# A change to a kernel

A Trainium2 kernel in raw Bass. Each change is traced through the code before it is run; then its result is given, and at the end why.

## The inputs

From the reference program:

~~~python
kernel_name = 'mk_gnn_preln_d1_gnn_r32_8099e9'
~~~

The reference program's inputs, by name, type and shape:

~~~text
x: float32 [50000, 128]
src: int32 [50000]
dst: int32 [50000]
edge_attr_128: float32 [50000, 128]
edge_type_8: int32 [50000]
L0_gnn_weight: float32 [2, 8, 128, 128]
L0_gnn_root: float32 [2, 128, 128]
L0_gnn_bias: float32 [2, 128]
L0_gnn_bn_gamma: float32 [2, 128]
L0_gnn_bn_beta: float32 [2, 128]
~~~

## The kernel

This version passes the check below. Parts that the changes do not touch are left out, as marked.

~~~python
import math
import concourse.bass as bass
from concourse import mybir
from contextlib import ExitStack
P = 128
FP32 = mybir.dt.float32
I32 = mybir.dt.int32
U32 = mybir.dt.uint32
BF16 = mybir.dt.bfloat16
ALU = mybir.AluOpType
ACT = mybir.ActivationFunctionType
BN_EPS = 1e-5
LN_EPS = 1e-5
def wait(eng, sem, value):
    if value > 0:
        eng.wait_ge(sem, value)
# ... lines 17 to 27 left out
def gnn_kernel(nc, x, src, dst, edge_attr, edge_type, weight, root, bias, gamma, beta, out):
    N, D = x.shape
    E = src.shape[0]
    L, R = weight.shape[0], weight.shape[1]
    assert D == P and edge_attr.shape == (E, D) and L == 2
    CW = 8
    F = -(-N // (P * CW)) * CW
    FE = F
    NC = F // CW
# ... lines 37 to 46 left out
    H = 4
    W4 = H * D
# ... lines 49 to 51 left out
    NG = -(-NT // H)
    FULLB = NT // P
    assert NB == FULLB + 1 and T * (P * FULLB) + T < E
    REST = NT - FULLB * P
    ENDW = E - (T * (NT - 1) - 1)
    HB, XB, SM, OB = 20, 4, 3, 4
    LEAD, LAST_LEAD = (20, 9), 7
    SLOTS = 4
# ... lines 60 to 66 stand in the diff
    KEPT = 38
    EARLY = [c for c in range(NC) if c not in HELD]
    NE = 2 * len(EARLY)
    ES = 7
    RI = 2 * SLOTS
    ROWS = [[c for c in range(NC) if c not in (HELD, OWN_FIRST)[l]] for l in range(2)]
    NR = [len(ROWS[l]) for l in range(2)]
    def own_half(g):
        k = (g - 6) // 2
        return k if g >= 6 and g % 2 == 0 and k < 2 * len(OWN_FIRST) else None
    assert 6 + 2 * 2 * len(OWN_FIRST) <= NG
    WITH_HALF = sorted(list(range(3, NG - 1, 2)) + list(range(26, 26 + 2 * (NE - 48), 2)))
    assert len(WITH_HALF) == NE and WITH_HALF[-1] < NG - 1
    def early_half(g):
        return WITH_HALF.index(g) if g in WITH_HALF else None
    ARENA = KEPT * CW * D
    def tiles(g):
        return [s * NG + g for s in range(H) if s * NG + g < NT]
    ORDER = [(g, t) for g in range(NG) for t in tiles(g)]
    assert sorted(t for g, t in ORDER) == list(range(NT)) and tiles(0) == [s * NG for s in range(H)]
    def sums_done(l, g):
        return l * NT + sum(len(tiles(k)) for k in range(g + 1))
    ctx = ExitStack()
    with ctx:
# ... lines 91 to 102 left out
        arena = sb("arena", [P, ARENA])
        chunk_mem = sb("chunk_mem", [P, 2 * SLOTS * CW * D])
        used = {"arena": 0, "chunk": 0}
        def part(which, mem, shape, dt=FP32):
            n = math.prod(shape[1:])
            flat = mem[:, used[which]:used[which] + n]
            used[which] += n
            if dt != FP32:
                flat = flat.bitcast(dt)
            if len(shape) == 3:
                flat = flat.rearrange("p (a b) -> p a b", a=shape[1])
            if len(shape) == 4:
                flat = flat.rearrange("p (a b c) -> p a b c", a=shape[1], b=shape[2])
            return flat
# ... lines 117 to 120 left out
        ident = sb("ident", [P, P])
# ... lines 122 to 125 left out
        root_sb = sb("root_sb", [P, L * D])
# ... lines 127 to 132 left out
        J = H - 1
# ... lines 134 to 165 left out
        through = sb("through", [P, 2])
# ... lines 167 to 172 left out
        mk_mem = early([P, MK * (R - 1) * W4])
# ... lines 174 to 194 left out
        xb = early([P, XB, H, D])
        MT = 4
        mt = early([P, MT, W4])
# ... lines 198 to 203 left out
        sm = early([P, SM, W4])
        yb = early([P, 2, H, D])
        ob = early([P, OB, H, D])
        hb_from = used["arena"]
        hb = early([P, HB, H, D])
        assert flags_from + R * FE <= used["arena"]
        eh_more = early([P, ES - SLOTS, H, D])
        tm_inv = ob[:, OB - 1, :, :]
        assert flags_from + R * FE <= used["arena"] - NB * P and NB == H
# ... lines 213 to 223 left out
        ht = sb("ht", [P, 2, CW * D])
# ... lines 225 to 235 left out
        dev_b = sb("dev_b", [P, 1])
        kept = arena[:, 0:KEPT * CW * D].rearrange("p (k n) -> p k n", k=KEPT)
        assert used["arena"] <= ARENA and used["chunk"] <= 2 * SLOTS * CW * D, used
        def words(a):
            return arena[:, a:a + CW * D]
# ... lines 241 to 253 stand in the diff
        YLATE = 19
        YI = 6
        y_from = hb_from - YI * CW * D
        assert XLATE % SLOTS == 0 and y_from >= YLATE * CW * D and hb_from >= 25 * CW * D
        HELD_SLOTS = [k for k in range(NG - HB, NG) if k % HB % 2 == 0 and k % HB + 1 < HB][:len(HELD)]
        assert len(HELD_SLOTS) == len(HELD)
        def place(l, c):
            return ROWS[l].index(c) % SLOTS
        def late(c):
            return ROWS[1].index(c) >= XLATE
        def rows_at(l, c):
            if l == 0 and c in HELD:
                k = HELD_SLOTS[HELD.index(c)] % HB
# ... lines 267 to 273 left out
        def acc_at(l, c):
            if l == 1:
                if c < YLATE:
                    return words(y_from + c % YI * CW * D).rearrange("p (c d) -> p c d", d=D)
                return ac[:, (c - YLATE) % SLOTS, :, :]
            s = c % RI
            if s < SLOTS:
                return ac[:, s, :, :]
            return mk_mem[:, (s - SLOTS) * CW * D:(s - SLOTS + 1) * CW * D].rearrange("p (c d) -> p c d", d=D)
        def flat_chunk(mem, s):
            return mem[:, s, :, :].rearrange("p c d -> p (c d)")
        def sums_at(c):
            k = c - KEPT
            if k < 0:
                return kept[:, c, :]
            if k < SPILLED + 2:
                return spare[:, k % 2, :]
            if c < NC - SLOTS:
                return flat_chunk(xc, place(1, c + 2))
            return flat_chunk(ac, (c - YLATE) % SLOTS)
        def spilled(c):
            return 0 <= c - KEPT < SPILLED
        def sums_last(c):
            return kept[:, c - KEPT, :] if spilled(c) else sums_at(c)
        XS = SLOTS + 1
        def x_last(c):
# ... lines 300 to 304 left out
            return ht[:, s - 2, :].rearrange("p (c d) -> p c d", d=D)
        assert SPILLED <= SLOTS
        def pb(name):
            return ctx.enter_context(nc.psum_tensor(name, [P, W4], FP32))
        ps_t = [pb("ps_t0"), pb("ps_t1")]
        ps_y = [pb("ps_y0"), pb("ps_y1")]
# ... lines 311 to 318 stand in the diff
        consts = sem("consts")
        blank = sem("blank")
        src_in = sem("src_in")
        tm_in = sem("tm_in")
# ... lines 323 to 371 left out
        join_ready = sem("join_ready")
# ... lines 373 to 379 left out
        first_ps = sem("first_ps")
        first_ready = sem("first_ready")
        ac_in = [sem(f"ac_in{s}") for s in range(RI)]
        held_added = sem("held_added")
# ... lines 384 to 392 left out
        hT_ready = sem("hT_ready")
        own_ps = sem("own_ps")
        sum_ready = sem("sum_ready")
        rows_out = [sem(f"rows_out{s}") for s in range(RI)]
        sT_ps = sem("sT_ps")
        stat_read = sem("stat_read")
        keep_ready = sem("keep_ready")
# ... lines 400 to 425 left out
        def half_rows(k):
            return EARLY[k // 2] * CR + (k % 2) * H
        def rows_of(g):
            return len(tiles(g)) if early_half(g) is None else 2 * H
        def late_chunks(c):
            return sum(1 for k in range(c) if k not in EARLY)
        def rows_count(l, c):
            before = ROWS[0] if l == 1 else ROWS[0][:ROWS[0].index(c) + 1]
            n = sum(16 if k in EARLY else 16 * len(row_parts(k)) for k in before if place(0, k) == place(l, c))
            return n if l == 0 else n + 16 * (ROWS[1].index(c) // SLOTS + 1)
        def turned_count(l, c):
            if l == 0:
                return c + 1
            return NC + sum(1 for k in ROWS[1] if k <= c)
# ... lines 440 to 443 left out
        def got_count(gg):
            return 16 * sum(len(tiles(k % NG)) for k in range(gg + 1) if hb_slot(k) == hb_slot(gg))
        def tiles_done(gg, ring):
            return sum(len(tiles(k % NG)) for k in range(gg % ring, gg + 1, ring))
        def out_count(c):
            s = c % SLOTS
            return 16 * (len(range(s, NC, RI)) + sum(len(row_parts(k)) for k in range(s, c + 1, SLOTS)))
        def y_in(c):
            return ac_in[c % YI] if c < YLATE else late_in[(c - YLATE) % SLOTS]
        def y_count(c):
            if c >= YLATE:
                return 16 * (len(range((c - YLATE) % SLOTS, NE, ES)) + (c - YLATE) // SLOTS + 1)
            return 16 * (len(range(c % YI, NC, RI)) + c // YI + 1)
        def all_stored(eng):
            for s in range(RI):
                eng.wait_ge(rows_out[s], 16 * len(range(s, NC, RI)))
# ... lines 460 to 467 left out
        def xb_count(gg):
            return 16 * sum(len(xb_parts(k % NG)) for k in range(gg % XB, gg + 1, XB))
        @block.sync
        def _(sp):
# ... lines 472 to 493 left out
            def edge_rows(g, l):
                gg = l * NG + g
                wait(sp, t_ready, gg - XB + 1)
# ... lines 497 to 507 left out
            def half_out(k):
                sp.wait_ge(eh_ready, k + 1)
                sp.dma_start(bass.AP(hn_tab.tensor, half_rows(k) * D, [[CW * D, P], [1, H * D]]),
                             eh_at(k).rearrange("p c d -> p (c d)")).then_inc(eh_out[k % ES], 16)
            for l in range(L):
                for n in range(NG):
# ... lines 514 to 516 left out
                    if l == 0 and k is not None:
                        wait(sp, eh_out[k % ES], 16 * (k // ES))
                        sp.dma_start(eh_at(k), bass.AP(x.tensor, half_rows(k) * D, [[CW * D, P], [1, H * D]])
# ... lines 520 to 526 left out
                    for i, c in enumerate(HELD):
# ... lines 528 to 530 left out
                    if l == 1 and n % 4 == 2 and n // 4 < len(OWN_FIRST):
# ... lines 532 to 535 left out
                            sp.wait_ge(ownT_ps, 2 * (i - 1))
                        table_dma(sp, own_at(i).rearrange("p (c d) -> p c d", d=D), h1_tab, OWN_FIRST[i], own_in[i % 2], True)
                def node_rows(k):
                    c = ROWS[l][k]
                    s = place(l, c)
# ... lines 541 to 547 stand in the diff
                if l == 0:
                    for g in range(NG - 4, NG):
                        if early_half(g) is not None:
                            half_out(early_half(g))
                    for s in range(ES):
                        sp.wait_ge(eh_out[s], 16 * len(range(s, NE, ES)))
                for k in range(SLOTS):
                    node_rows(k)
                sp.wait_ge(joined, 16 * (l + 1))
                for c in range(NC):
# ... lines 558 to 565 stand in the diff
                        table_dma(sp, acc_at(0, c), acc[0], c, ac_in[c % RI], True)
                    else:
# ... lines 568 to 577 stand in the diff
                    sp.wait_ge(own_ps, 2 * turned_count(1, NC - 1))
                if SLOTS <= c < SLOTS + SPILLED:
                    sp.wait_ge(f_out[c % SLOTS], out_count(c - SLOTS))
                elif c >= SLOTS + SPILLED:
                    sp.wait_ge(fT_ps, 2 * (c - SLOTS + 1))
# ... lines 583 to 588 left out
            for s in range(SLOTS):
                last = max(k for k in range(NC) if k % SLOTS == s)
                sp.wait_ge(f_out[s], out_count(last))
        @block.gpsimd
        def _(pool):
            own = Chain(pool, pool_own)
            gp = nc.gpsimd
            own.link(gp.memset(ident[:, :], 0.0))
            gp.affine_select(out=ident[:, :], in_=ident[:, :], compare_op=ALU.not_equal, fill=1.0, base=0,
                             pattern=[[-1, P]], channel_multiplier=1).then_inc(consts, 1)
            own.link(gp.memset(rank_w[:, :], float(2 * P + 1)))
            gp.affine_select(out=rank_w[:, :], in_=rank_w[:, :], compare_op=ALU.is_gt, fill=1.0, base=0,
                             pattern=[[-1, P]], channel_multiplier=1).then_inc(consts, 1)
            gp.iota(spare_i[:, :, :], pattern=[[P * P, NB], [1, P]], base=SPARE_ROW, channel_multiplier=P).then_inc(consts, 1)
            gp.iota(places_i[:, :], pattern=[[-1, P]], base=P, channel_multiplier=0).then_inc(consts, 1)
            gp.iota(iota_i[:, :], pattern=[[1, P]], base=0, channel_multiplier=0).then_inc(consts, 1)
            gp.iota(pidx_i[:, :], pattern=[[0, 1]], base=0, channel_multiplier=1).then_inc(consts, 1)
# ... lines 606 to 614 left out
            def scatter(g, t, l, add):
# ... lines 616 to 620 left out
                how = {"compute_op": ALU.add, "bounds_check": N - 1, "oob_is_err": False} if add else {}
                pool.indirect_dma_start(out=acc[l], out_offset=at(idx_t[:, t:t + 1]), in_=ob[:, gg % OB, t // NG, :],
                                        in_offset=None, **how).then_inc(scat_out[gg % OB], 16)
            def scatter_alone(g, t, l):
# ... lines 625 to 628 left out
                elif gg > 0:
                    pool.wait_ge(scat_out[(gg - 1) % OB], 16 * tiles_done(gg - 1, OB))
                scatter(g, t, l, True)
            def gathers_before(n, l):
                first, least = LEAD[l] * H, LAST_LEAD * H
                return min(NT, first + n * (NT - first) // (NT - least))
            def join_streams(l):
                for s in range(OB):
                    last = max(k for k in range((l + 1) * NG) if k % OB == s)
                    pool.wait_ge(scat_out[s], 16 * tiles_done(last, OB))
                pool.wait_ge(join_at_ready, 1)
                pool.wait_ge(join_ready, l + 1)
                pool.indirect_dma_start(out=acc[l], out_offset=at(join_at[:, 0:1]), in_=join_sum[:, :], in_offset=None,
                                        bounds_check=N - 1, oob_is_err=False, compute_op=ALU.add).then_inc(joined, 16)
# ... lines 643 to 645 left out
            def layers(put):
                for l in range(L):
# ... lines 648 to 655 left out
                    for n, (g, t) in enumerate(ORDER):
# ... lines 657 to 662 left out
            with pool.If(unsorted > 0):
                pool.wait_ge(cidx_ready, 1)
                pool.wait_ge(counts_zero, 16 * CZ)
                for j in range(FE):
                    wait(pool, counted, 16 * j)
                    pool.indirect_dma_start(out=key_count, out_offset=at(add_i[:, j:j + 1]), in_=in_tile[:, j:j + 1],
                                            in_offset=None, compute_op=ALU.add).then_inc(counted, 16)
                pool.wait_ge(counted, 16 * FE)
                for j in range(FE):
                    pool.indirect_dma_start(out=total[:, j:j + 1], out_offset=None, in_=key_count,
                                            in_offset=at(key_i[:, j:j + 1])).then_inc(cnt_got, 16)
# ... lines 674 to 684 stand in the diff
            own = Chain(dve, dve_own)
            v.memset(tm_src[:, :, :], 0).then_inc(blank, 1)
            v.memset(tm_type[:, :, :], 0)
            v.memset(tm_dst[:, FULLB, :], PADDST)
            v.memset(tm_dst[0:1, 0, 0:1], -1)
# ... lines 690 to 702 left out
            own.link(v.tensor_scalar(back[:, :], iota_f[:, :], -1.0, float(P - 1), ALU.mult, ALU.add))
            dve.wait_ge(cols_ps, 1)
            v.tensor_copy(src_t[:, :], ps_t[0][:, :]).then_inc(src_ready, 1)
# ... lines 706 to 714 left out
            own.mark(v.tensor_scalar(agree[:, :, :], keep[:, :, :], -1.0, 1.0, ALU.mult, ALU.add))
# ... lines 716 to 720 left out
            turned = slice(None, None, -1)
            own.link(v.tensor_tensor_scan(slot[:, :, :].rearrange("p b e -> p (b e)")[:, turned],
                                          agree[:, :, :].rearrange("p b e -> p (b e)")[:, turned],
                                          kill[:, :, :].rearrange("p b e -> p (b e)")[:, turned], 0.0, ALU.mult, ALU.add))
            own.link(v.tensor_tensor(kill[:, :, :], dstf[:, :, 0:P], spare_row[:, :, :], ALU.subtract))
            own.link(v.tensor_tensor(keep[:, :, :], kill[:, :, :], keep[:, :, :], ALU.mult))
            own.mark(v.tensor_tensor(kill[:, :, turned], keep[:, :, :], spare_row[:, :, :], ALU.add))
            own.link(v.memset(agree[:, :, :], BIG))
            own.link(v.tensor_tensor(goes_on[:, :].unsqueeze(2), dstf[:, :, T:P], dstf[:, :, P:P + 1], ALU.is_equal))
            own.link(v.scalar_tensor_tensor(goes_on[:, :].unsqueeze(2), dstf[:, :, T:P], -BIG, goes_on[:, :].unsqueeze(2),
                                            ALU.add, ALU.mult))
            own.link(v.tensor_scalar(agree[:, :, 0:1], goes_on[:, :].unsqueeze(2), BIG, None, ALU.add))
            dve.sem_inc(cols_ready, 1)
            dve.wait_ge(cols_ps, 2)
            own.link(v.tensor_copy(dst_t[:, :], ps_t[1][:, :]))
            dve.wait_ge(flag_ps, 1)
            v.tensor_scalar(flag_i[:, :], ps_s[0][0:1, 0:1], 0.5, None, ALU.is_gt).then_inc(flag_ready, 1)
            dve.wait_ge(cols_ps, 3)
            v.tensor_copy(ikey_t[:, :], ps_o[0][:, :])
            own.link(v.tensor_copy(idx_t[:, :], ps_y[0][:, :]))
            own.link(v.tensor_copy(join_row[:, :], ps_o[1][0:1, NG - 1:J * NG:NG]))
            v.tensor_copy(ident_b[:, :], ident[:, :])
# ... lines 743 to 752 left out
            ways = ((as_prev[:, :], slice(None)), (as_next[:, :], slice(None, None, -1)))
            def scan(to, same, add, initial, way):
                return v.tensor_tensor_scan(to[:, way], same[:, way], add[:, way], initial, ALU.mult, ALU.add)
# ... lines 756 to 758 left out
            own.mark(scan(reach[0][:, 0:FE - 1], as_next[:, 0:FE - 1], zcol[:, 0:FE - 1], 1.0, slice(None, None, -1)))
            own.link(scan(reach[1][:, 1:FE], as_prev[:, 1:FE], zcol[:, 1:FE], 1.0, slice(None)))
            own.mark(v.tensor_tensor(through[:, 0:1], as_prev[:, 0:1], reach[0][:, 0:1], ALU.mult))
            own.mark(v.tensor_tensor(through[:, 1:2], as_next[:, FE - 1:FE], reach[1][:, FE - 1:FE], ALU.mult))
            for r in range(R):
                for w, to in enumerate((is_type[:, r, :], both[r])):
                    own.mark(v.scalar_tensor_tensor(to, type_f[:, :], float(r), reach[w], ALU.is_equal, ALU.mult,
# ... lines 766 to 772 left out
            own.link(v.tensor_copy(row_in[:, :, :].rearrange("r k p -> r (k p)"), ps_y[1][0:R, :]))
            own.mark(scan(row_carry[:, 0, 1:P + 1], row_in[:, 2, :], row_in[:, 0, :], 0.0, slice(None)))
            own.link(scan(row_carry[:, 1, 0:P], row_in[:, 3, :], row_in[:, 1, :], 0.0, slice(None, None, -1)))
            dve.sem_inc(carries_ready, 1)
            dve.wait_ge(carries_ps, 1)
            own.link(v.tensor_copy(carry_in[:, :, :].rearrange("p w r -> p (w r)"), ps_s[1][:, 0:2 * R]))
            counts = ((run[:, :], key[:, :]), (tmp[:, :], in_tile[:, :]))
            scanned, added = {}, {}
            for r in range(R + 2):
                if r < R:
                    for w, (same, way) in enumerate(ways):
# ... lines 784 to 787 left out
                if 0 <= r - 1 < R:
                    dve.wait_ge(dve_own, scanned[r - 1])
                    own.mark(v.tensor_tensor(both[r - 1], counts[(r - 1) % 2][0], counts[(r - 1) % 2][1], ALU.add))
# ... lines 791 to 795 left out
            own.link(v.tensor_scalar(total[:, :], ps_o[1][:, 0:FE], -1.0, None, ALU.add))
            dve.wait_ge(flag_ready, 1)
            unsorted = dve.value_load(flag_i[0:1, 0:1], min_val=0, max_val=1)
            with dve.If(unsorted > 0):
                slow = Chain(dve, dve_slow)
                slow.link(v.scalar_tensor_tensor(key[:, :], type_f[:, :], float(NROWS), dst_f, ALU.mult, ALU.add))
                slow.link(v.tensor_copy(key_i[:, :], key[:, :]))
                dve.sem_inc(keys_ready, 1)
                def over_equal(col, weights, how, val, n):
                    dve.wait_ge(keyb_ps, n + 1)
                    slow.link(v.tensor_scalar(same_key[:, :], ps_t[n % 2][:, 0:D], col, None, ALU.is_equal))
# ... lines 807 to 820 left out
                slow.link(v.tensor_scalar(firsts, ikey_t[:, :], pidx[:, 0:1], float(P), ALU.add, ALU.is_equal))
                slow.link(v.scalar_tensor_tensor(firsts, dst_t[:, :], -BIG, firsts, ALU.add, ALU.mult))
                slow.link(v.tensor_scalar(idx_t[:, :], firsts, BIG, None, ALU.add))
                slow.link(v.tensor_scalar(ikey_t[:, :], ikey_t[:, :], -1.0, float(P), ALU.mult, ALU.add))
# ... lines 825 to 830 left out
            def counts_in():
                dve.wait_ge(inv_ps, 1)
                own.link(v.tensor_copy(inv_t[:, :], ps_t[1][:, :]))
# ... lines 834 to 839 left out
            def flat(ap):
                return ap.rearrange("p c d -> p (c d)")
            def group_stats(g):
# ... lines 843 to 847 left out
                if k is not None:
                    dve.wait_ge(eh_in[k % ES], 16 * (k // ES + 1))
                    for j in range(H):
                        own.mark(v.bn_stats(st6[:, H + j, :], eh_at(k)[:, j, :]))
# ... lines 852 to 856 left out
                v.tensor_scalar(ve[:, 0:w], mv[:, 0:w, 1], LN_EPS, None, ALU.add).then_inc(ve_ready, 1)
            def group_scales(g):
                w = rows_of(g)
                wait(dve, h_ready, g - 1)
# ... lines 861 to 864 left out
            def edge_sum(g, l):
# ... lines 866 to 869 left out
                if l == 0:
                    dve.wait_ge(h_ready, g + 1)
                    dve.wait_ge(xb_in[gg % XB], xb_count(gg))
                    v.tensor_tensor(flat(h4), flat(h4), flat(x4), ALU.add).then_inc(t_ready, 1)
                else:
                    dve.wait_ge(got[hb_slot(gg)], got_count(gg))
                    own.link(v.tensor_tensor(h4, h4, bn_b[:, 0, :].unsqueeze(1).to_broadcast([P, w, D]), ALU.mult))
                    own.link(v.tensor_tensor(h4, h4, bn_b[:, 1, :].unsqueeze(1).to_broadcast([P, w, D]), ALU.add))
                    dve.wait_ge(xb_in[gg % XB], xb_count(gg))
                    v.scalar_tensor_tensor(flat(h4), flat(h4), 0.0, flat(x4), ALU.max, ALU.add).then_inc(t_ready, 1)
            def by_type(g, l):
# ... lines 881 to 885 left out
                wait(dve, y_ps, gg - MKS[l] + 1)
# ... lines 887 to 890 left out
            def same_node(g, l):
# ... lines 892 to 895 left out
                for t in tiles(g):
                    c = slice(t // NG * D, (t // NG + 1) * D)
# ... lines 898 to 900 left out
            def join_plan():
                own.link(v.tensor_tensor(join_same[:, :], join_row[:, 0:J - 1], join_row[:, 1:J], ALU.is_equal))
                own.mark(v.scalar_tensor_tensor(join_to[:, 0:J - 1], join_same[:, :], BIG, join_row[:, 0:J - 1], ALU.mult, ALU.add))
# ... lines 904 to 910 left out
            def join_rows():
                dve.wait_ge(join_to_ps, 1)
                v.tensor_copy(join_at[:, :], ps_t[1][0:J, 0:1]).then_inc(join_at_ready, 1)
            for l in range(L):
# ... lines 915 to 931 left out
                def row_stats(c):
                    dve.wait_ge(held_in, 16 * sum(len(row_parts(k)) for k in HELD))
# ... lines 934 to 939 left out
                    v.tensor_scalar(ve[:, :], mv[:, :, 1], LN_EPS, None, ALU.add).then_inc(nve_ready, 1)
                def row_scales(c):
                    u = late_chunks(c)
                    wait(dve, nh_ready, u - 1)
# ... lines 944 to 959 stand in the diff
                        if l == 0:
# ... lines 961 to 967 stand in the diff
                if l == 0:
                    for c in range(-3, NC + 2):
                        if c + 2 in HELD:
                            row_scales(c + 2)
                        if c + 3 in HELD:
                            row_stats(c + 3)
                        if 0 <= c - 1 < NC:
                            add_own(c - 1)
# ... lines 976 to 986 stand in the diff
                v.tensor_scalar(bsd[:, :], bmv[:, 1:2], BN_EPS, None, ALU.add).then_inc(bn_var, 1)
                own.link(v.tensor_tensor(mean_b[:, :], bmv[:, 0:1], vec[:, 3 * l:3 * l + 1], ALU.add))
                own.link(v.tensor_tensor(dev_b[:, :], vec[:, 3 * l:3 * l + 1], mean_b[:, :], ALU.subtract))
                dve.wait_ge(bn_sd, l + 1)
                own.link(v.reciprocal(brs[:, :], bsq[:, :]))
                own.link(v.tensor_tensor(bn_col[:, l, 0:1], brs[:, :], vec[:, 3 * l + 1:3 * l + 2], ALU.mult))
                v.scalar_tensor_tensor(bn_col[:, l, 1:2], dev_b[:, :], bn_col[:, l, 0:1], vec[:, 3 * l + 2:3 * l + 3],
                                       ALU.mult, ALU.add).then_inc(bn_ready, 1)
                if l == 0:
                    dve.wait_ge(bnb_ps, 1)
                    own.link(v.tensor_copy(bn_b[:, :, :].rearrange("p k d -> p (k d)"), ps_o[0][:, 0:2 * D]))
                    dve.sem_inc(bnb_ready, 1)
            for c in range(NC):
                dve.wait_ge(x_in[c % XS], 16 * sum(len(row_parts(k)) for k in range(c % XS, c + 1, XS)))
                for q in range(2):
                    dve.wait_ge(fT_ps, 2 * c + q + 1)
                    rows = flat(x_last(c)[:, q * H:q * H + H, :])
                    v.tensor_tensor(rows, rows, ps_t[q][:, :], ALU.add).then_inc(f_ready, 1)
        @block.scalar
        def _(act):
            a_ = nc.scalar
            act.wait_ge(blank, 3)
            for l in range(L):
                with nc.allow_non_contiguous_dma(reason="single columns, once"):
                    for k, p in enumerate((bias, gamma, beta)):
# ... lines 1012 to 1014 left out
                act.dma_start(root_sb[:, l * D:(l + 1) * D], root[l]).then_inc(params_in, 16)
# ... lines 1016 to 1026 left out
            def root_of(g):
                w = rows_of(g)
                act.wait_ge(ve_ready, g + 1)
                a_.activation(sd[:, 0:w], ve[:, 0:w], ACT.Sqrt).then_inc(sd_ready, 1)
            def normalised(g):
                act.wait_ge(rs_ready, g + 1)
                k = early_half(g)
                if k is not None:
                    for j in range(H):
                        row = eh_at(k)[:, j, :]
                        ins = a_.activation(row, row, ACT.Relu, scale=rstd[:, g % 2, H + j:H + j + 1],
                                            bias=nmr[:, g % 2, H + j:H + j + 1])
                    ins.then_inc(eh_ready, 1)
                for j in range(len(tiles(g))):
                    row = hb[:, hb_slot(g), j, :]
                    ins = a_.activation(row, row, ACT.Relu, scale=rstd[:, g % 2, j:j + 1], bias=nmr[:, g % 2, j:j + 1])
                ins.then_inc(h_ready, 1)
            def message(g, l):
# ... lines 1045 to 1047 left out
                wait(act, y_ps, gg - MT + 1)
                a_.activation(mt[:, gg % MT, 0:n], ps_turn[:, 0:n], ACT.Relu).then_inc(m_ready, 1)
            def products_out(g, l):
# ... lines 1051 to 1055 left out
                a_.activation(yb[:, gg % 2, 0:w, :].rearrange("p w d -> p (w d)"), ps_y[gg % 2][:, 0:w * D],
                              ACT.Copy).then_inc(yb_ready, 1)
            def carry(g, l):
# ... lines 1059 to 1061 left out
                to = yb[0:1, gg % 2, 0:w, :].rearrange("p w d -> p (w d)")
                if g == 0:
                    a_.activation(to, zeros[0:1, 0:w * D], ACT.Copy).then_inc(carried, 1)
                else:
                    act.wait_ge(o_ps, sums_done(l, g - 1))
                    a_.activation(to, ps_o[(gg - 1) % 2][0:1, 0:w * D], ACT.Copy).then_inc(carried, 1)
            def sums_out(g, l):
# ... lines 1069 to 1073 left out
                a_.activation(ob[:, gg % OB, 0:w, :].rearrange("p w d -> p (w d)"), ps_o[gg % 2][:, 0:w * D],
                              ACT.Copy).then_inc(ob_ready, 1)
            def first_turned(k):
                act.wait_ge(ownT_ps, k + 1)
                if k >= 2:
                    act.wait_ge(first_ps, k - 1)
                a_.activation(ht[:, k % 2, 0:W4], ps_t[1][:, :], ACT.Relu, scale=bn_col[:, 0, 0:1],
                              bias=bn_col[:, 0, 1:2]).then_inc(ownT_ready, 1)
            def first_out(k):
                act.wait_ge(first_ps, k + 1)
                a_.activation(own_at(k // 2)[:, k % 2 * W4:(k % 2 + 1) * W4], ps_t[1][:, :], ACT.Copy).then_inc(first_ready, 1)
            for l in range(L):
# ... lines 1086 to 1103 left out
                wait(act, joined, 16 * l)
                a_.activation(join_sum[:, :], ps_y[0][0:J, 0:D], ACT.Copy).then_inc(join_ready, 1)
                def own_rows(c, l=l):
                    u = turned_count(l, c) - 1
                    for q in range(2):
                        act.wait_ge(hT_ps, u + 1)
                        wait(act, own_ps, 2 * (u - 2) + q + 1)
                        part_ = ht[:, u % 2, q * W4:(q + 1) * W4]
                        if l == 0:
                            ins = a_.activation(part_, ps_t[q][:, :], ACT.Copy)
                        else:
                            ins = a_.activation(part_, ps_t[q][:, :], ACT.Relu, scale=bn_col[:, 0, 0:1], bias=bn_col[:, 0, 1:2])
                        ins.then_inc(hT_ready, 1)
                def rows_scaled(c):
                    u = late_chunks(c)
                    act.wait_ge(nrs_ready, u + 1)
                    for j in range(CW):
                        row = rows_at(0, c)[:, j, :]
                        ins = a_.activation(row, row, ACT.Relu, scale=rstd[:, u % 2, j:j + 1], bias=nmr[:, u % 2, j:j + 1])
                    ins.then_inc(nh_ready, 1)
                def store_sums(c):
# ... lines 1125 to 1139 stand in the diff
                        if 0 <= c < NC:
                            own_rows(c)
                        if 0 <= c - 2 < NC:
                            store_sums(c - 2)
                        if c + 2 in HELD:
                            rows_scaled(c + 2)
                        if c + 3 in HELD:
                            act.wait_ge(nve_ready, late_chunks(c + 3) + 1)
                            a_.activation(sd[:, :], ve[:, :], ACT.Sqrt).then_inc(nsd_ready, 1)
                else:
# ... lines 1150 to 1156 stand in the diff
            act.wait_ge(bn_ready, 2)
            for c in range(NC + 1):
                if c < NC:
                    if spilled(c):
                        act.wait_ge(spill_in[(c - KEPT) % 2], 16 * ((c - KEPT) // 2 + 1))
                    sums = sums_last(c)
                    for q in range(2):
                        part_ = sums[:, q * W4:(q + 1) * W4]
                        a_.activation(part_, part_, ACT.Identity, scale=bn_col[:, 1, 0:1], bias=bn_col[:, 1, 1:2]).then_inc(aff_ready, 1)
# ... lines 1166 to 1170 left out
        def _(pe):
            te = nc.tensor
            def on_all(to, col):
                return te.matmul(to, col.to_broadcast([P, P]), ident[:, :], start=True, stop=True)
            def cols(bank, of):
                for b in range(NB):
                    last = te.transpose(bank[:, b * P:(b + 1) * P], of[:, b, 0:P], ident[:, :])
                return last
            pe.wait_ge(consts, 6)
            pe.wait_ge(cols_ready, 1)
            cols(ps_t[0], srcf).then_inc(cols_ps, 1)
            pe.wait_ge(cols_ready, 2)
            cols(ps_t[1], dstf).then_inc(cols_ps, 1)
            pe.wait_ge(falls_ready, 1)
            te.matmul(ps_s[0][:, 0:1], ones[:, :], falls[:, :], start=True, stop=True).then_inc(flag_ps, 1)
            pe.wait_ge(cols_ready, 3)
            cols(ps_o[0], slot)
            cols(ps_y[0], kill)
            cols(ps_o[1], agree).then_inc(cols_ps, 1)
            pe.wait_ge(tails_ready, 1)
            for w in range(2):
                te.matmul(ps_y[1][0:R, w * P:(w + 1) * P], tails[:, w, :], ident[:, :], start=True, stop=True)
                last = te.matmul(ps_y[1][0:R, (2 + w) * P:(3 + w) * P], through[:, w:w + 1].to_broadcast([P, R]), ident[:, :],
                                 start=True, stop=True)
            last.then_inc(rows_ps, 1)
            pe.wait_ge(carries_ready, 1)
            for w in range(2):
                last = te.matmul(ps_s[1][:, w * R:(w + 1) * R], row_carry[:, w, w:w + P], ident[0:R, 0:R], start=True, stop=True)
            last.then_inc(carries_ps, 1)
            for r in range(R):
                pe.wait_ge(both_ready, r + 1)
                last = te.matmul(ps_o[1][:, 0:FE], ident[:, :], both[r], start=r == 0, stop=r == R - 1)
            last.then_inc(total_ps, 1)
            pe.wait_ge(flag_ready, 1)
            unsorted = pe.value_load(flag_i[0:1, 0:1], min_val=0, max_val=1)
            with pe.If(unsorted > 0):
                pe.wait_ge(keys_ready, 1)
                for n in range(FE + NTP):
                    wait(pe, keyb_read, n - 1)
                    col = key[:, n:n + 1] if n < FE else dst_t[:, n - FE:n - FE + 1]
                    on_all(ps_t[n % 2][:, 0:D], col).then_inc(keyb_ps, 1)
# ... lines 1212 to 1215 left out
            def turn(g, l):
                gg = l * NG + g
                pe.wait_ge(t_ready, gg + 1)
                wait(pe, m_ready, gg)
                for j in range(len(tiles(g))):
                    last = te.transpose(ps_turn[:, j * D:(j + 1) * D], hb[:, hb_slot(gg), j, :], ident[:, :])
                last.then_inc(tr_ps, 1)
            def spread(bank, g):
                for t in tiles(g):
                    j = t // NG
                    last = te.matmul(bank[:, j * D:(j + 1) * D], ident_b[:, t % P:t % P + 1].to_broadcast([P, P]),
                                     rows_b[:, t // P, :], start=True, stop=True)
                return last
            def types(g, l):
                gg = l * NG + g
                wait(pe, mk_ready, gg - 1)
                spread(ps_type[gg % 2], g).then_inc(types_ps, 1)
            def products(g, j, l):
# ... lines 1234 to 1236 left out
                c = slice(j * D, (j + 1) * D)
                if j == 0:
                    pe.wait_ge(mk_ready, gg + 1)
                    wait(pe, yb_ready, gg - 1)
                for r in range(R - 1):
                    te.matmul(ps_y[gg % 2][:, c], mk[:, gg % MKS[l], r, c], w_sb[l][:, r * D:(r + 1) * D], start=r == 0, stop=False)
                last = te.matmul(ps_y[gg % 2][:, c], mt[:, gg % MT, c], w_sb[l][:, (R - 1) * D:R * D], start=False, stop=True)
                if j == len(tiles(g)) - 1:
                    last.then_inc(y_ps, 1)
            def node_sums(g, l):
# ... lines 1247 to 1249 left out
                wait(pe, ob_ready, gg - 1)
                for j in range(len(tiles(g))):
                    c = slice(j * D, (j + 1) * D)
                    te.matmul(ps_o[gg % 2][:, c], sm[:, gg % SM, c], yb[:, gg % 2, j, :], start=True, stop=True).then_inc(o_ps, 1)
            def first_rows(k):
                i = k // 2
                pe.wait_ge(own_in[i % 2], 16 * (i // 2 + 1))
                wait(pe, first_ready, k)
                for j in range(H):
                    a = (k % 2 * H + j) * D
                    last = te.transpose(ps_t[1][:, j * D:(j + 1) * D], own_at(i)[:, a:a + D], ident[:, :])
# ... lines 1261 to 1270 stand in the diff
                        pe.wait_ge(tminv_in, 32)
                        cols(ps_t[1], tm_inv).then_inc(inv_ps, 1)
                    for j in range(H):
                        if l == 1 and j == 2 and own_half(i) is not None:
                            first_rows(own_half(i))
# ... lines 1276 to 1284 left out
                    if l == 0 and i == 10:
                        pe.wait_ge(join_set, 1)
                        te.matmul(ps_t[1][0:J, 0:1], join_to[:, :], ones[0:1, 0:1], start=True, stop=True).then_inc(join_to_ps, 1)
                pe.wait_ge(ob_ready, (l + 1) * NG)
                for s in range(J):
                    last = te.matmul(ps_y[0][0:J, 0:D], join_mix[:, s, :], ob[0:1, (l * NG + NG - 1) % OB, s, :],
                                     start=s == 0, stop=s == J - 1)
                last.then_inc(join_ps, 1)
                def rows_turned(c, l=l):
                    if l == 0 and c not in EARLY:
                        pe.wait_ge(nh_ready, late_chunks(c) + 1)
                    else:
                        pe.wait_ge(xc_in[place(l, c)], rows_count(l, c))
                    wait(pe, hT_ready, 2 * (turned_count(l, c) - 1))
# ... lines 1299 to 1335 stand in the diff
                        last = on_all(ps_o[0][:, k * D:(k + 1) * D], bn_col[:, 0, k:k + 1])
                    last.then_inc(bnb_ps, 1)
                    pe.wait_ge(bnb_ready, 1)
            for c in range(NC):
                sums = sums_last(c)
                for q in range(2):
                    pe.wait_ge(aff_ready, 2 * c + q + 1)
                    wait(pe, f_ready, 2 * (c - 1) + q + 1)
                    for j in range(H):
                        a = (q * H + j) * D
                        last = te.transpose(ps_t[q][:, j * D:(j + 1) * D], sums[:, a:a + D], ident[:, :])
                    last.then_inc(fT_ps, 1)
# ... lines 1348 to 1364 left out
~~~

## The check

Each version is built for the chip and then run in the instruction-level simulator with its race detector on. The run must end, and the outputs must be finite and agree with the reference within bounds. A version can fail by a data race, a semaphore race, a deadlock, NaN or inf, wrong values, a read of memory that it has not written, or a refusal by the build. The simulator fills memory that was never written with NaN and refuses most reads of bytes that still belong to an earlier tile.

## Change 1, to the kernel above

~~~diff
--- before.py
+++ after.py
@@ -60,7 +60,7 @@
     AHEAD = 2
     RING = (HB, 9)
     HELD = [6 * i + 6 for i in range(8)]
-    OWN_FIRST = sorted([*range(0, 37, 2), 27, 31, 37])
+    OWN_FIRST = sorted([0, 1, *range(4, 37, 2), 27, 31, 37])
     ZW = 14 * D
     ZN = F * D // ZW
     CZ = -(-((KEYS + P) // P) // ZW)
@@ -241,13 +241,14 @@
         ZFREE = 2 * R * D + W4 + 2 * D
         assert ZFREE + CW * D == mk_from and 11 * CW * D >= mk_from + MKS[1] * (R - 1) * W4
         assert 14 * CW * D <= mk_from + MKS[0] * (R - 1) * W4 and hb_from + RING[1] * W4 <= 31 * CW * D and R * D == CW * D
-        own_place = {0: words(0), 2: words(ZFREE)}
+        own_place = {0: words(0), 1: words(ZFREE)}
         own_place.update({c: kept[:, k, :] for c, k in zip((6, 8, 10), (11, 12, 13))})
         own_place.update({c: ac[:, s, :, :].rearrange("p c d -> p (c d)") for s, c in enumerate((4, 12, 14, 16))})
         own_place.update({c: xc[:, s, :, :].rearrange("p c d -> p (c d)") for s, c in enumerate((18, 20, 22, 24))})
         own_place.update({c: kept[:, 31 + k, :] for k, c in enumerate((26, 28, 30, 32, 34, 36, 37))})
         own_place.update({27: spare[:, 0, :], 31: spare[:, 1, :]})
         assert sorted(own_place) == OWN_FIRST
+        STOOD = {2: 1, 11: 6, 13: 10, 33: 30, 35: 34}
         def own_at(i):
             return own_place[OWN_FIRST[i]]
         XLATE = ROWS[1].index(25)
@@ -311,8 +312,14 @@
         ps_o = [pb("ps_o0"), pb("ps_o1")]
         ps_s = [pb("ps_s0"), pb("ps_s1")]
         ps_turn, ps_type = ps_t[0], ps_s
-        def own_banks(l, c):
-            return (ps_o, ps_y)[(c if l == 0 else ROWS[1].index(c)) % 2]
+        def own_banks(c):
+            return (ps_o, ps_y)[c % 2]
+        def sum_banks(c):
+            return (ps_s, ps_y, ps_o)[c % 3]
+        def owns_done(c):
+            return 2 * sum(1 for k in OWN_FIRST if k <= c)
+        def keeps_done(c):
+            return 2 * sum(1 for k in ROWS[1] if k <= c)
         pool_own = sem("pool_own")
         dve_own = sem("dve_own")
         dve_slow = sem("dve_slow")
@@ -541,7 +548,7 @@
                     if l == 1 and k < SLOTS:
                         sp.wait_ge(tr_ps, NG + NG - RING[1] + 2 * k + 2)
                     elif l == 1 and XLATE <= k < XLATE + SLOTS:
-                        sp.wait_ge(held_added, OWN_FIRST.index((18, 20, 22, 24)[k - XLATE]) + 1)
+                        sp.wait_ge(held_added, owns_done((18, 20, 22, 24)[k - XLATE]))
                     elif k >= SLOTS:
                         sp.wait_ge(hT_ps, turned_count(l, ROWS[l][k - SLOTS]))
                     table_dma(sp, rows_at(l, c), (hn_tab, h1_tab)[l], c, xc_in[s], True)
@@ -558,8 +565,6 @@
                     s = c % SLOTS
                     if c + AHEAD < NC and c + AHEAD in ROWS[l][SLOTS:] and l == 0:
                         node_rows(ROWS[l].index(c + AHEAD))
-                    if l == 1 and c in ROWS[1] and ROWS[1].index(c) + AHEAD + 1 in range(SLOTS, NR[1]):
-                        node_rows(ROWS[1].index(c) + AHEAD + 1)
                     if l == 0:
                         wait(sp, sT_ps, c - RI + 1)
                         wait(sp, rows_out[c % RI], 16 * (c // RI))
@@ -568,10 +573,12 @@
                         if YI <= c < YLATE:
                             sp.wait_ge(sT_ps, NC + c - YI + 1)
                         elif YLATE <= c < YLATE + SLOTS:
-                            sp.wait_ge(held_added, OWN_FIRST.index((4, 12, 14, 16)[c - YLATE]) + 1)
+                            sp.wait_ge(held_added, owns_done((4, 12, 14, 16)[c - YLATE]))
                         elif c >= YLATE + SLOTS:
                             sp.wait_ge(sT_ps, NC + c - SLOTS + 1)
                         table_dma(sp, acc_at(1, c), acc[1], c, y_in(c), True)
+                        if c + AHEAD in ROWS[1][SLOTS:]:
+                            node_rows(ROWS[1].index(c + AHEAD))
             sp.wait_ge(hT_ps, turned_count(1, NC - 1))
             for c in range(NC):
                 if c == 2:
@@ -674,11 +681,6 @@
                 layers(scatter_alone)
             with pool.Else():
                 layers(lambda g, t, l: scatter(g, t, l, False))
-            for i, c in enumerate(OWN_FIRST):
-                pool.wait_ge(first_ready, 2 * i + 2)
-                pool.wait_ge(y_in(c), y_count(c))
-                rows = acc_at(1, c).rearrange("p c d -> p (c d)")
-                gp.tensor_tensor(rows, rows, own_at(i), ALU.add).then_inc(held_added, 1)
         @block.vector
         def _(dve):
             v = nc.vector
@@ -944,16 +946,19 @@
                     dve.wait_ge(nsd_ready, u + 1)
                     own.link(v.reciprocal(rstd[:, u % 2, :], sd[:, :]))
                     v.scalar_tensor_tensor(nmr[:, u % 2, :], mv[:, :, 0], -1.0, rstd[:, u % 2, :], ALU.mult, ALU.mult).then_inc(nrs_ready, 1)
-                def add_own(c, l=l):
-                    u = turned_count(l, c) - 1
-                    if l == 0:
-                        dve.wait_ge(ac_in[c % RI], 16 * (c // RI + 1))
-                    else:
-                        dve.wait_ge(y_in(c), y_count(c))
+                def add_own(c):
+                    dve.wait_ge(ac_in[c % RI], 16 * (c // RI + 1))
                     for q in range(2):
-                        rows = flat(acc_at(l, c)[:, q * H:q * H + H, :])
-                        dve.wait_ge(own_ps, 2 * u + q + 1)
-                        v.tensor_tensor(rows, rows, own_banks(l, c)[q][:, :], ALU.add).then_inc(sum_ready, 1)
+                        rows = flat(acc_at(0, c)[:, q * H:q * H + H, :])
+                        dve.wait_ge(own_ps, 2 * c + q + 1)
+                        v.tensor_tensor(rows, rows, own_banks(c)[q][:, :], ALU.add).then_inc(sum_ready, 1)
+                def add_held(c):
+                    i = OWN_FIRST.index(c)
+                    dve.wait_ge(first_ready, 2 * i + 2)
+                    dve.wait_ge(sT_ps, NC + c + 1)
+                    for q in range(2):
+                        cols_ = slice(q * W4, (q + 1) * W4)
+                        v.tensor_tensor(sums_at(c)[:, cols_], sum_banks(c)[q][:, :], own_at(i)[:, cols_], ALU.add).then_inc(held_added, 1)
                 def features(c):
                     n = row_parts(c)[-1][1]
                     for q in range(2):
@@ -961,7 +966,10 @@
                             dve.wait_ge(sT_ps, c + 1)
                             rows = ps_s[q][:, :]
                         else:
-                            dve.wait_ge(keep_ready, 2 * c + q + 1)
+                            if c in OWN_FIRST:
+                                dve.wait_ge(held_added, owns_done(c) - 1 + q)
+                            else:
+                                dve.wait_ge(keep_ready, keeps_done(c) - 1 + q)
                             rows = sums_at(c)[:, q * W4:(q + 1) * W4]
                         ins = v.bn_stats(bstat[:, 2 * c + q, :], rows.rearrange("p (w d) -> p w d", d=D)[:, :, 0:n])
                         ins.then_inc(stat_read, 1)
@@ -976,11 +984,11 @@
                         if c >= 2:
                             features(c - 2)
                 else:
-                    for c in range(NC + 2):
-                        if c - 1 in ROWS[1]:
-                            add_own(c - 1)
-                        if c >= 2:
-                            features(c - 2)
+                    for c in range(NC + 1):
+                        if c in OWN_FIRST:
+                            add_held(c)
+                        if c >= 1:
+                            features(c - 1)
                 dve.wait_ge(params_in, 16 * 5 * L)
                 dve.wait_ge(stat_read, 2 * NC * (l + 1))
                 own.link(v.bn_aggr(bmv[:, :], bstat[:, :, :].rearrange("p n k -> p (n k)")))
@@ -1125,15 +1133,18 @@
                     act.wait_ge(sum_ready, 2 * c + 2)
                     table_dma(act, acc_at(0, c), h1_tab, c, rows_out[c % RI], False)
                 def keep_sums(c):
+                    u = turned_count(1, c) - 1
+                    if c in STOOD:
+                        act.wait_ge(held_added, owns_done(STOOD[c]))
                     for q in range(2):
-                        act.wait_ge(sT_ps, NC + c + 1)
+                        act.wait_ge(own_ps, 2 * u + q + 1)
                         k = c - KEPT
                         if 2 <= k < SPILLED + 2:
                             act.wait_ge(spill_out[k % 2], 16 * (k // 2))
                             act.wait_ge(stat_read, 2 * NC + 2 * (c - 2) + q + 1)
-                        a_.activation(sums_at(c)[:, q * W4:(q + 1) * W4], ps_s[q][:, :], ACT.Copy).then_inc(keep_ready, 1)
+                        a_.activation(sums_at(c)[:, q * W4:(q + 1) * W4], sum_banks(c)[q][:, :], ACT.Copy).then_inc(keep_ready, 1)
                     if spilled(c):
-                        act.wait_ge(keep_ready, 2 * c + 2)
+                        act.wait_ge(keep_ready, keeps_done(c))
                         act.dma_start(spill[:, k * CW * D:(k + 1) * CW * D], sums_at(c)).then_inc(spill_out[k % 2], 16)
                 if l == 0:
                     for c in range(-3, NC + 2):
@@ -1150,7 +1161,7 @@
                     for c in range(NC + 2):
                         if c in ROWS[1]:
                             own_rows(c)
-                        if c >= 2:
+                        if c - 2 in ROWS[1]:
                             keep_sums(c - 2)
                 act.wait_ge(bn_var, l + 1)
                 a_.activation(bsq[:, :], bsd[:, :], ACT.Sqrt).then_inc(bn_sd, 1)
@@ -1261,10 +1272,7 @@
                 last.then_inc(ownT_ps, 1)
             def first_product(k):
                 pe.wait_ge(ownT_ready, k + 1)
-                for j in range(H):
-                    last = te.matmul(ps_t[1][:, j * D:(j + 1) * D], ht[:, k % 2, j * D:(j + 1) * D], root_sb[:, D:2 * D],
-                                     start=True, stop=True)
-                last.then_inc(first_ps, 1)
+                te.matmul(ps_t[1][:, :], root_sb[:, D:2 * D], ht[:, k % 2, 0:W4], start=True, stop=True).then_inc(first_ps, 1)
             for l in range(L):
                 for i in range(-2, NG + 1):
                     if l == 0 and i == 0:
@@ -1299,37 +1307,60 @@
                     for j in range(CW):
                         last = te.transpose(ps_t[j // H][:, (j % H) * D:(j % H + 1) * D], rows_at(l, c)[:, j, :], ident[:, :])
                     last.then_inc(hT_ps, 1)
-                def own_product(c, l=l):
-                    u = turned_count(l, c) - 1
+                def own_product(c):
                     for q in range(2):
-                        pe.wait_ge(hT_ready, 2 * u + q + 1)
-                        wait(pe, sum_ready, 2 * (u - 2) + q + 1)
+                        pe.wait_ge(hT_ready, 2 * c + q + 1)
+                        wait(pe, sum_ready, 2 * (c - 2) + q + 1)
                         for j in range(H):
                             k = (q * H + j) * D
-                            last = te.matmul(own_banks(l, c)[q][:, j * D:(j + 1) * D], ht[:, u % 2, k:k + D], root_sb[:, l * D:(l + 1) * D],
+                            last = te.matmul(own_banks(c)[q][:, j * D:(j + 1) * D], ht[:, c % 2, k:k + D], root_sb[:, 0:D],
                                              start=True, stop=True)
                         last.then_inc(own_ps, 1)
                 def sums_turned(c, l=l):
-                    if l == 1 and c in OWN_FIRST:
-                        pe.wait_ge(held_added, OWN_FIRST.index(c) + 1)
-                    else:
-                        pe.wait_ge(sum_ready, 2 * turned_count(l, c))
                     if l == 0:
+                        pe.wait_ge(sum_ready, 2 * c + 2)
                         wait(pe, stat_read, 2 * c)
                     else:
-                        pe.wait_ge(stat_read, 2 * NC)
-                        wait(pe, keep_ready, 2 * c)
+                        pe.wait_ge(y_in(c), y_count(c))
+                        if c == 0:
+                            pe.wait_ge(stat_read, 2 * NC)
+                        elif c == 1:
+                            pe.wait_ge(join_ready, 2)
+                        elif c - 3 in OWN_FIRST:
+                            pe.wait_ge(held_added, owns_done(c - 3))
+                        elif c >= 3:
+                            pe.wait_ge(keep_ready, keeps_done(c - 3))
+                    to = ps_s if l == 0 else sum_banks(c)
+                    alone = l == 0 or c in OWN_FIRST
                     for j in range(CW):
-                        last = te.transpose(ps_s[j // H][:, (j % H) * D:(j % H + 1) * D], acc_at(l, c)[:, j, :], ident[:, :])
+                        last = te.matmul(to[j // H][:, (j % H) * D:(j % H + 1) * D], acc_at(l, c)[:, j, :], ident[:, :],
+                                         is_transpose=True, start=alone or j % H == 0, stop=alone)
                     last.then_inc(sT_ps, 1)
-                behind = 2
-                for c in range(NC + behind):
-                    if c < NC and (l == 0 or c not in OWN_FIRST):
-                        rows_turned(c)
-                    if 0 <= c - 1 < NC and (l == 0 or c - 1 not in OWN_FIRST):
-                        own_product(c - 1)
-                    if c >= behind:
-                        sums_turned(c - behind)
+                def product_added(c):
+                    u = turned_count(1, c) - 1
+                    for q in range(2):
+                        pe.wait_ge(hT_ready, 2 * u + q + 1)
+                        for j in range(H):
+                            k = (q * H + j) * D
+                            last = te.matmul(sum_banks(c)[q][:, j * D:(j + 1) * D], root_sb[:, D:2 * D], ht[:, u % 2, k:k + D],
+                                             start=False, stop=j == H - 1)
+                        last.then_inc(own_ps, 1)
+                if l == 0:
+                    for c in range(NC + 2):
+                        if c < NC:
+                            rows_turned(c)
+                        if 0 <= c - 1 < NC:
+                            own_product(c - 1)
+                        if c >= 2:
+                            sums_turned(c - 2)
+                else:
+                    for c in range(NC + 2):
+                        if c >= 2:
+                            sums_turned(c - 2)
+                        if c - 2 in ROWS[1]:
+                            product_added(c - 2)
+                        if c in ROWS[1]:
+                            rows_turned(c)
                 if l == 0:
                     pe.wait_ge(bn_ready, 1)
                     for k in range(2):
~~~

### Trace

1. Hunks in order.
- OWN_FIRST swaps chunk 2 for chunk 1.
- `own_place` puts 1 at `words(ZFREE)`, and `STOOD` is new.
- `own_banks(c)` is layer 0 only. `sum_banks(c)` rotates ps_s, ps_y, ps_o. `owns_done` and `keeps_done` are new.
- SP waits on `held_added` are rescaled, and layer 1 row loads move behind the acc load.
- The Pool adds into y are removed. DVE `add_held` now writes `sums_at(c)`.
- `features` waits on held_added or the recounted keep_ready, with a lag of 1.
- ACT `keep_sums` covers only ROWS[1] and waits own_ps.
- `first_product` swaps its operands into one 512-column matmul.
- Layer 1 PE transposes y into `sum_banks`, then adds the product there with start=False.

2. Sets. OWN_FIRST is 0, 1, 4, 6, ..., 36 plus 27, 31, 37, which is 22 entries. `own_place` has 2+3+4+4+7+2 = 22, so its assert holds. ROWS[1] starts 2, 3, 5, 7, 9, ..., 23 (indices 0 to 11), then 25 at index 12, 29, 33, 35, 38, and so on. XLATE = 12, divisible by 4. Every index in OWN_FIRST is unchanged except that entry 1 names chunk 1.

3. Layout of the product. `lhsT.T @ rhs` with root as lhsT and `ht` [d_in, rows] as rhs gives [d_out, rows]. The transposed y has columns j*D by row, the same layout. `first_product` fills 512 fp32 columns, exactly one 2 KiB bank, and `first_out` stores half `k % 2` of `own_at`. `add_held` adds the same half q. Values agree.

4. Does the accumulation survive the written bits? For chunk 2, banks ps_o: j = 0 has start=True and clears its bank. j = 1, 2, 3 have start=False on clear bits, so they overwrite and set them. The Trainium skill's PSUM page says an fp32 transpose sets its bits and that a matmul without `first_mm` then adds. The products at start=False therefore add, once each. Each of the two banks gets its own start at j % 4 == 0, and its stop comes at the last product. For held chunks each transpose has start=True and nothing is accumulated. The arithmetic holds.

5. Bank reuse. Chunk 0 takes ps_s after `stat_read` 2*NC; the types readers are behind the mk_ready waits in `products`. Chunk 1 takes ps_y, where ps_y[0] holds the join product; `join_ready` 2 follows ACT's read. Chunk 2 takes ps_o after `ob_ready` (l+1)*NG. Chunk 3 waits held_added `owns_done(0)` = 2, chunk 4 waits 4, chunk 5 waits keep_ready `keeps_done(2)` = 2. Chunk 34 waits `owns_done(31)`. ACT reads bank q only after own_ps 2*u+q+1, while PE writes the other bank. No collision.

6. Does a keep write land on an unread own product? With CW*D = R*D, R = 8 and ZFREE = 16D+4D+2D = 22D, so chunk 1's product covers 22D to 30D, inside kept[2] and kept[3]. keep_sums(2) waits `owns_done(1)` = 4 through STOOD, and keep_sums(3) follows on ACT. kept[11] and kept[13] hold 6 and 10: STOOD has both. kept[12] holds 8 and is written by DVE itself, after its features(8) waited held_added `owns_done(8)`. kept[33] holds 30 and kept[35] holds 34: both listed. kept[31], [32], [34] hold 26, 28, 32 and are DVE writes made later, after features(26), (28) and (32) waited held_added for those chunks. 36, 37 and 0 are in place over exactly equal ranges. spare[0] and spare[1] hold 27 and 31; PE's chunks 30 and 34 waited for those, and keep_sums(38) and (39) wait for later PE work. Closed for all 22.

7. Late sums living in row slots. `sums_at(c)` past the spare range is xc slot `place(1, c+2)`. On PE, product_added(c) now precedes rows_turned(c+2), so own_ps can be met while that slot is still to be read. Could ACT overwrite it? In ACT's loop `own_rows(c)` comes before `keep_sums(c - 2)`, and own_rows(c+2) waits `hT_ps` for u+1, which is exactly that row transpose. Closed. The last four chunks go over their own y slot in ac after their own transposes.

8. y and row memory under kept. y_from is at least 19 chunks, so writes to kept[0..18] miss it. keep_sums(19) waits own_ps of 19, after chunk 18's transpose on in-order PE. Early rows are outside xc from XLATE on; their exact address is left out. The printed limit puts the hb ring at 25 chunks or higher, and 23, the last early row, is transposed before anything reaches kept[25].

9. SP loads. Chunk 9 (k=4) is loaded at SP c=7 and waits hT_ps of chunk 2. k=12 (chunk 25), at c=23, waits `owns_done(18)`; PE turned 18 at iteration 20, after rows 17, so xc_in[0] has no two unobserved loads. k=13 against rows 19 and held 20, k=14 against 21 and 22, k=15 against 23 and 24 behave alike. y loads 19 to 22 wait held 4, 12, 14, 16, whose products sit in ac 0 to 3. Load c in 6..18 waits the transpose of c-6; PE itself waited y_in(c-6) first, so the counts are observed.

10. Cycles. PE iteration c runs sums c-2, product c-2, rows c. Product c-2 needs own_rows(c-2), which waits own_ps of two kept chunks earlier: already issued. ACT at c=35 runs keep_sums(33) and needs held 30. DVE adds 30 after features(28), which needs no later keep. keep_sums(40) waits stat_read of 38, done at DVE iteration 39 from keep_sums(38). The last rows load, for c = NC-1 at SP c = NC-3, waits hT_ps four kept rows back. SP's acc load waits c-4, PE iteration c-2, needing rows up to c-3, loaded earlier. No cycle.

11. Counts and DVE operands. Held features wait `owns_done(c) - 1 + q`, so values 1 and 2 for chunk 0. Kept ones wait `keeps_done(c) - 1 + q`, and spill waits `keeps_done(c)`. The wait on held_added also covers DVE's read-after-write. `add_held` reads one PSUM operand and one SBUF operand and writes fp32 SBUF: legal. The removed Pool waits on first_ready and y_in reappear on DVE and PE. sum_ready stops at 2*NC, and every printed waiter on it now belongs to layer 0.

12. ps_t[1] at the first layer 1 `rows_turned`: first_out reads it on ACT. ACT's loop order there is left out, but ACT is FIFO and PE waits ob_ready 2*NG first; the change does not alter that hand-over. `ht` is freed by ACT's own first_ps waits.

13. The riskiest new access is ACT's write of late sums over an xc row slot, closed by own_rows(c+2) waiting hT_ps. Next are the STOOD places, all accounted for. No fault was found, so the forecast is a pass, with residual doubt over unprinted waits.

Verdict before the run: it passes the check (chance of passing: 84 in 100).

### Result

The version passed the check. It also gave the right result on a Trainium2 chip.

## Why change 1 passed

A near version failed with a data race:

~~~text
RaceCondition: Single-core race (core 0)
WRITE(arena) without proper synchronization with prior op READ(arena) which is DVE instruction #4905, but this WRITE is only synchronized with DVE instructions through #4900.
Prior Instruction I-28238 : DVE TensorTensor wait:S[sT_ps]>=84 out=[dt.float32@arena_set+34816:[[38912, 128], [1, 512]]] in=[dt.float32@ps_y0_set:[[512, 128], [1, 512]], dt.float32@arena_set+35840:[[38912, 128], [1, 512]]] op=AluOpType.add  update:S[held_added]++1
[cut]
~~~

From that version to this one:

~~~diff
--- before.py
+++ after.py
@@ -249,4 +249,5 @@
         own_place.update({27: spare[:, 0, :], 31: spare[:, 1, :]})
         assert sorted(own_place) == OWN_FIRST
+        STOOD = {2: 1, 11: 6, 13: 10, 33: 30, 35: 34}
         def own_at(i):
             return own_place[OWN_FIRST[i]]
@@ -1134,6 +1135,6 @@
                 def keep_sums(c):
                     u = turned_count(1, c) - 1
-                    if c == 2:
-                        act.wait_ge(held_added, owns_done(1))
+                    if c in STOOD:
+                        act.wait_ge(held_added, owns_done(STOOD[c]))
                     for q in range(2):
                         act.wait_ge(own_ps, 2 * u + q + 1)
~~~

`own_place` puts the finished product of a held chunk where a kept chunk's sums later go: chunk 34's product lies in `kept[35]`. DVE reads it in `add_held(34)`, and ACT overwrites it in `keep_sums(35)`.

PE's bank rotation orders DVE only through chunk 32 there, since `sums_turned(35)` waits `owns_done(c - 3)`. The wait on `own_ps` adds nothing about DVE's read of chunk 34. The line that closes it is `act.wait_ge(held_added, owns_done(STOOD[c]))`, with `35: 34` in `STOOD`.

The near version waited only for `c == 2`. Its message fits exactly. Output 34816 is 34 × 1024 and input 35840 is 35 × 1024. The bank is `ps_y0`, as 34 % 3 = 1. `sT_ps` at 84 is `NC + 34 + 1` with NC = 49.

Counting DVE instructions back from #4905 gives two `features(32)`, two `features(31)`, then #4900, the second add of chunk 32. The message does not name the writer; it is likely `keep_sums(35)`.

The code and the message decide this: another engine's overwrite needs a wait that covers the last reader. The pairs 11/6, 13/10 and 33/30 have waits in `STOOD` too; no message shows them.

The trace in hindsight. The forecast was right. Step 6 decided it: it matched the places in `own_place` with the chunks that ACT writes and found each covered, by `STOOD` or by a wait already made. Its 22D to 30D span and its 33/30 and 35/34 pairs recount correctly.

Step 8 is badly worded in "Early rows are outside xc from XLATE on": early rows are those before `XLATE`, rows from `XLATE` on are the late ones, and loads 12 to 15 wait for held chunks 18, 20, 22 and 24 to release xc.

Step 8 on the address of early rows and step 12 on ACT's order rested on left-out lines. The pass settles those doubts for the checker, and the chip gave the right result. Step 13 ranked the xc row slot as riskiest; the near version shows that one `STOOD` place, `kept[35]`, was where a wait was actually missing.

To carry over. When a change lets one engine read an operand parked in memory that another engine later overwrites, pair each parked place with its later writer and check that the writer waits for that very read. A wait from bank rotation may reach only a chunk or two short of it.
